# A change to a kernel

A Trainium2 kernel in raw Bass. Each change is traced through the code before it is run; then its result is given, and at the end why.

## The inputs

From the reference program:

~~~python
kernel_name = 'mk_adaln_attn_ffn_d1_seqx_r4_61bf44'
~~~

The reference program's inputs, by name, type and shape:

~~~text
x: float32 [32, 64, 256]
itok_B_0_7: int32 [32]
itok_B_0_8: int32 [32]
L0_cond_weight: float32 [8, 256, 256]
L0_cond_bias: float32 [8, 256]
L0_attn_Wq: float32 [256, 256]
L0_attn_bq: float32 [256]
L0_attn_Wk: float32 [256, 256]
L0_attn_bk: float32 [256]
L0_attn_Wv: float32 [256, 256]
L0_attn_bv: float32 [256]
L0_attn_Wo: float32 [256, 256]
L0_attn_bo: float32 [256]
L0_attn_alpha: float32 [16, 5]
L0_attn_phi: float32 [16, 5]
L0_attn_temperature: float32 [1]
L0_attn_gamma: float32 [256]
L0_attn_beta: float32 [256]
L0_cond2_W1: float32 [10, 256, 64]
L0_cond2_b1: float32 [10, 64]
L0_cond2_W2: float32 [10, 64, 256]
L0_cond2_b2: float32 [10, 256]
L0_cond2_gamma: float32 [10, 256]
L0_cond2_beta: float32 [10, 256]
L0_ffn_wf: float32 [256, 256]
L0_ffn_uf: float32 [256, 256]
L0_ffn_bf: float32 [256]
L0_ffn_wi: float32 [256, 256]
L0_ffn_ui: float32 [256, 256]
L0_ffn_bi: float32 [256]
L0_ffn_wc: float32 [256, 256]
L0_ffn_uc: float32 [256, 256]
L0_ffn_bc: float32 [256]
L0_ffn_wo: float32 [256, 256]
L0_ffn_uo: float32 [256, 256]
L0_ffn_bo: float32 [256]
L0_ffn_in_c: float32 [256]
~~~

## The kernel

This version passes the check below.

~~~python
import math
from contextlib import ExitStack
import concourse.bass as bass
from concourse import mybir
P = 128
F32 = mybir.dt.float32
I32 = mybir.dt.int32
ALU = mybir.AluOpType
ACT = mybir.ActivationFunctionType
B, L, D = 32, 64, 256
KC = D // P
H, HD = 16, 16
GB = 8
NG = B // GB
NT = GB * L
HC = H // KC
NP = H // 2
PC = NP // KC
TB = 2
TC = GB // TB
NTILE = KC * TC
A = 64
NF = 5
FREQS = (31.0, 37.0, 41.0, 43.0, 47.0)
NSUB, NLANG = 8, 10
EPS_LN, EPS_W = 1e-5, 1e-10
GATES = 3
WC_COLS = KC * D + KC
WA_COLS = KC * A + 3 * KC
W2_COLS = D + 1
TURN_BITS = 20
TURN = float(1 << TURN_BITS)
PI_LOW = 3.1415925
ROUND = 1.5 * 2.0 ** 23
TWO_PI_HI = 6.28125
TWO_PI_LO = 2 * math.pi - TWO_PI_HI
C_BQ, C_BK, C_BO, C_GAMMA, C_BETA, C_BOUT = 0, 2, 4, 6, 8, 10
C_TEMP, C_EPS = 12, 13
C_ALPHA = 14
C_PHI = C_ALPHA + NP * NF
C_COLS = C_PHI + NP * NF
LINKS = 11
REC_SLOT = 5
UNITS = 2 * NF + 1
WEIGHTED_AT = {1: 4, 4: 5, 7: 6}
TILE_AT = {1: 0, 2: 1, 3: 2, 4: 3}
SINES_AT = {1: 6, 4: 7, 6: 8}
WEIGHTS_AT = {2: 5, 5: 6, 7: 7}
def wait(eng, sem, value):
    if not (isinstance(value, int) and value <= 0):
        eng.wait_ge(sem, value)
def build(nc, x_in, ids_in, small_in, cond_in, down_in, up_in, wq_in, wk_in, wv_in, bv_in, wo_in,
          gate_w_in, gate_u_in, gate_b_in, c0_in, c0t_in, wout_in, uout_in, eye_in, out):
    with ExitStack() as ctx:
        def sb(name, shape, dt=F32):
            return ctx.enter_context(nc.sbuf_tensor(name, shape, dt))
        def pb(name, shape, dt=F32):
            return ctx.enter_context(nc.psum_tensor(name, shape, dt))
        def sem(name):
            return ctx.enter_context(nc.semaphore(name))
        ids = sb("ids", [1, 2 * B], I32)
        small = sb("small", [P, C_COLS])
        wq = sb("wq", [P, KC, D])
        wk = sb("wk", [P, KC, D])
        wv = sb("wv", [P, KC, 2, P])
        bv = sb("bv", [P, P])
        wo = sb("wo", [P, KC, D])
        gate_w = sb("gate_w", [P, KC, 2, GATES * P])
        gate_u = sb("gate_u", [P, KC, 2, GATES * P])
        gate_b = sb("gate_b", [P, GATES * P])
        wout = sb("wout", [P, KC, D])
        uout = sb("uout", [P, KC, D])
        eye = sb("eye", [P, P])
        mean_w = sb("mean_w", [P, P])
        pair_ones = sb("pair_ones", [P, 32])
        qs = sb("qs", [P, 4])
        bqs = sb("bqs", [P, KC])
        phase = sb("phase", [P, NP * NF])
        turns = sb("turns", [P, NP * NF])
        xg = sb("xg", [P, KC, NT])
        wc = sb("wc", [P, GB, WC_COLS])
        yT = sb("yT", [P, KC, NT])
        qT = sb("qT", [P, KC, NT])
        kT = sb("kT", [P, KC, NT])
        qm = sb("qm", [P, KC, GB, 2, PC, L])
        vz = sb("vz", [P, GB, NP, 32])
        sc = sb("sc", [P, NP, GB, L])
        ang = sb("ang", [P, 2, NF, NT], I32)
        att = sb("att", [P, KC, NT])
        rden = sb("rden", [P, NT])
        xr = sb("xr", [P, KC, NT])
        wa = sb("wa", [P, GB, WA_COLS])
        w2 = sb("w2", [A, GB, W2_COLS])
        oT = sb("oT", [P, KC, NT])
        sq = sb("sq", [P, KC, NT])
        rstd = sb("rstd", [P, NT])
        x1g = sb("x1g", [P, KC, NT])
        hT = sb("hT", [A, GB, L])
        zT = sb("zT", [P, KC, NT])
        x1_dram = nc.dram_tensor("x1_kept", (NG, P, KC, NT), F32, kind="Internal").ap()
        x1_all = qm[:].rearrange("p c b u k n -> p (c b u k n)").rearrange("p (o g n) -> p o g n", o=2, g=NG)[:, 0]
        go_all = sb("go_all", [P, NG, KC, NT])
        cst = sb("cst", [P, P])
        cT = sb("cT", [P, KC, L])
        pre = sb("pre", [P, GATES * P])
        gat = sb("gat", [P, GATES * P])
        fc = sb("fc", [P, 2, P])
        hoc = sb("hoc", [P, KC, L])
        pf = pb("pf", [P, KC, NT])
        pr = pb("pr", [P, KC, NT])
        ps = pb("ps", [P, NT])
        pnum = pb("pnum", [P, NT])
        pden = pb("pden", [P, NT])
        pgate = pb("pgate", [P, NT])
        pgates = (pgate[:, 0:GATES * P], pr[:, 0, 0:GATES * P])
        pct = pr[:, 1, 0:P]
        small_in_s, front_in, attention_in, rest_in = sem("small_in"), sem("front_in"), sem("attention_in"), sem("rest_in")
        ids_s, setup_pool, setup_dve = sem("ids_loaded"), sem("setup_pool"), sem("setup_dve")
        setup_link, rest_link = sem("setup_link"), sem("rest_link")
        x_loaded, wc_loaded, xr_loaded, wa_loaded = sem("x_loaded"), sem("wc_loaded"), sem("xr_loaded"), sem("wa_loaded")
        rest_free = sem("rest_free")
        cond_done, y_ready, q_done, q_ready = sem("cond_done"), sem("y_ready"), sem("q_done"), sem("q_ready")
        qm_loaded = [sem(f"qm_loaded{c}") for c in range(KC)]
        k_done, k_ready, v_done, v_ready = sem("k_done"), sem("k_ready"), sem("v_done"), sem("v_ready")
        s_done, s_copied = sem("s_done"), sem("s_copied")
        angle_raw, angle_ready, sine_ready = sem("angle_raw"), sem("angle_ready"), sem("sine_ready")
        score_part, score_ready, w_ready = sem("score_part"), sem("score_ready"), sem("w_ready")
        pv_done, att_part, att_ready = sem("pv_done"), sem("att_part"), sem("att_ready")
        o_done, o_ready = sem("o_done"), sem("o_ready")
        mean_done, dev_ready, sq_ready = sem("mean_done"), sem("dev_ready"), sem("sq_ready")
        var_done, std_ready = sem("var_done"), sem("std_ready")
        x1_ready, x1_kept, down_done, h_ready = sem("x1_ready"), sem("x1_kept"), sem("down_done"), sem("h_ready")
        up_done, x2_ready, z_ready = sem("up_done"), sem("x2_ready"), sem("z_ready")
        go_done, go_kept = sem("go_done"), sem("go_kept")
        gate_done, pre_ready, gate_ready, cell = sem("gate_done"), sem("pre_ready"), sem("gate_ready"), sem("cell")
        c_ready, ct_done, ct_ready = sem("c_ready"), sem("ct_done"), sem("ct_ready")
        x1_loaded = sem("x1_loaded")
        hoc_done, hoc_ready = sem("hoc_done"), sem("hoc_ready")
        tail_sum, tail_tanh, tail_out, stored = sem("tail_sum"), sem("tail_tanh"), sem("tail_out"), sem("stored")
        front_consts = ((wq, wq_in), (wk, wk_in))
        attention_consts = ((wv, wv_in), (bv, bv_in), (wo, wo_in), (eye, eye_in))
        rest_consts = ((wout, wout_in), (gate_w, gate_w_in), (gate_u, gate_u_in), (gate_b, gate_b_in), (cst, c0_in),
                       (cT, c0t_in), (uout, uout_in))
        block = ctx.enter_context(nc.Block())
        def scal(col):
            return small[:, col:col + 1]
        def by_batch(ap):
            return ap.rearrange("p (b n) -> p b n", b=GB)
        def rounds(eng, step, first=True):
            if first:
                step(0, rest=False, attention=True, front=True)
            with eng.Fori(1, NG - 1) as i:
                step(i, rest=True, attention=True, front=True)
            step(NG - 1, rest=True, attention=True, front=False)
            step(NG, rest=True, attention=False, front=False)
        @block.sync
        def _(sp):
            def load_front(g):
                sp.dma_start(xg[:], x_in[bass.ds(g, 1)].rearrange("a p c n -> p (a c) n")).then_inc(x_loaded, 16)
                for b in range(GB):
                    s = sp.value_load(ids[0:1, bass.ds(g * GB + b, 1)], min_val=0, max_val=NSUB - 1)
                    sp.dma_start(wc[:, b, :], cond_in[bass.ds(s, 1)].rearrange("a p n -> p (a n)")).then_inc(wc_loaded, 16)
            def load_rest(g):
                sp.dma_start(xr[:], x_in[bass.ds(g, 1)].rearrange("a p c n -> p (a c) n")).then_inc(xr_loaded, 16)
                for b in range(GB):
                    s = sp.value_load(ids[0:1, bass.ds(g * GB + (B + b), 1)], min_val=0, max_val=NLANG - 1)
                    sp.dma_start(wa[:, b, :], down_in[bass.ds(s, 1)].rearrange("a p n -> p (a n)")).then_inc(wa_loaded, 16)
                    sp.dma_start(w2[:, b, :], up_in[bass.ds(s, 1)].rearrange("a p n -> p (a n)")).then_inc(wa_loaded, 16)
            def spread_q(g):
                sp.wait_ge(q_ready, g + 1)
                for c in range(KC):
                    for h in range(HC):
                        r = slice(HD * h, HD * h + HD)
                        sp.dma_start(qm[r, c, :, h % 2, h // 2, :], by_batch(qT[r, c, :])).then_inc(qm_loaded[c], 16)
            sp.dma_start(ids[:, :], ids_in).then_inc(ids_s, 16)
            sp.dma_start(small[:], small_in).then_inc(small_in_s, 16)
            sp.wait_ge(ids_s, 16)
            load_front(0)
            for consts, loaded in ((front_consts, front_in), (attention_consts, attention_in), (rest_consts, rest_in)):
                for dst, src in consts:
                    sp.dma_start(dst[:], src).then_inc(loaded, 16)
            sp.wait_ge(setup_pool, 6)
            spread_q(0)
            def step(i, rest, attention, front):
                if front:
                    sp.wait_ge(y_ready, i + 1)
                    load_front(i + 1)
                if rest:
                    sp.wait_ge(rest_free, i)
                    load_rest(i - 1)
                if front:
                    spread_q(i + 1)
            rounds(sp, step)
            sp.wait_ge(s_done, NG * NTILE)
            sp.wait_ge(x1_kept, 16 * NG)
            sp.dma_start(x1_all.rearrange("p g (c n) -> p g c n", c=KC), x1_dram.rearrange("g p c n -> p g c n")).then_inc(x1_loaded, 16)
            with sp.Fori(0, NG) as g:
                sp.wait_ge(tail_out, g + 1)
                sp.dma_start(out[bass.ds(g, 1)].rearrange("a p c n -> p (a c) n"),
                             go_all[:, bass.ds(g, 1), :, :].rearrange("p a c n -> p (a c) n")).then_inc(stored, 16)
            sp.wait_ge(stored, 16 * NG)
        @block.gpsimd
        def _(pool):
            pool.memset(qm[:], 0.0).then_inc(setup_pool, 1)
            pool.memset(mean_w[:], 1.0 / D).then_inc(setup_pool, 1)
            pool.memset(pair_ones[:], 0.0).then_inc(setup_pool, 1)
            pool.memset(vz[:], 0.0).then_inc(setup_pool, 1)
            pool.wait_ge(setup_pool, 4)
            pool.memset(pair_ones[0:L, 0:HD], 1.0).then_inc(setup_pool, 1)
            pool.memset(pair_ones[L:P, HD:2 * HD], 1.0).then_inc(setup_pool, 1)
            pool.wait_ge(setup_pool, 6)
            pool.sem_inc(rest_free, 1)
            with pool.Fori(0, NG) as g:
                pool.wait_ge(x1_ready, g + 1)
                pool.dma_start(x1_dram[bass.ds(g, 1)].rearrange("a p c n -> p (a c) n"), x1g[:]).then_inc(x1_kept, 16)
        @block.tensor
        def _(pe):
            def project(dst, w, src):
                for oc in range(KC):
                    for kc in range(KC):
                        mm = pe.matmul(dst[:, oc, :], w[:, kc, oc * P:(oc + 1) * P], src[:, kc, :],
                                       start=(kc == 0), stop=(kc == KC - 1))
                return mm
            def average(dst, src):
                for kc in range(KC):
                    mm = pe.matmul(dst, mean_w[:, :], src[:, kc, :], start=(kc == 0), stop=(kc == KC - 1))
                return mm
            def condition(g, batches):
                if batches[0] == 0:
                    pe.wait_ge(x_loaded, g * 16 + 16)
                    pe.wait_ge(wc_loaded, g * (16 * GB) + 16 * GB)
                for b in batches:
                    for oc in range(KC):
                        for kc in range(KC):
                            mm = pe.matmul(pf[:, oc, b * L:(b + 1) * L], wc[:, b, kc * D + oc * P:kc * D + (oc + 1) * P],
                                           xg[:, kc, b * L:(b + 1) * L], start=(kc == 0), stop=(kc == KC - 1))
                if batches[-1] == GB - 1:
                    mm.then_inc(cond_done, 1)
            def queries(g):
                pe.wait_ge(y_ready, g + 1)
                project(pf, wq, yT).then_inc(q_done, 1)
            def keys(g):
                pe.wait_ge(q_ready, g + 1)
                project(pf, wk, yT).then_inc(k_done, 1)
            def values(g):
                pe.wait_ge(k_ready, g + 1)
                pvw = pf[:].rearrange("p c (b n) -> p (c b) n", n=P)
                for b in range(GB):
                    for kc in range(KC):
                        for u in range(2):
                            mm = pe.matmul(pvw[u * L:(u + 1) * L, b, :], yT[:, kc, b * L:(b + 1) * L], wv[:, kc, u, :],
                                           start=(kc == 0), stop=(kc == KC - 1))
                mm.then_inc(v_done, 1)
            def scores(g, tiles):
                for t in tiles:
                    c = t // TC
                    if t % TC == 0:
                        pe.wait_ge(k_ready, g + 1)
                        pe.wait_ge(qm_loaded[c], g * (16 * HC) + 16 * HC)
                    wait(pe, s_copied, g * NTILE + t)
                    for n in range(TB):
                        b = (t % TC) * TB + n
                        for u in range(2):
                            mm = pe.matmul(ps[u * L:(u + 1) * L, n * PC * L:(n + 1) * PC * L],
                                           kT[:, c, b * L:(b + 1) * L], qm[:, c, b, u, :, :], start=True, stop=True)
                    mm.then_inc(s_done, 1)
            def weighted(g, p):
                m = slice(32 * (p % PC), 32 * (p % PC) + 32)
                pe.wait_ge(w_ready, g * NP + (p + 1))
                if p == 0:
                    pe.wait_ge(v_ready, g + 1)
                if p % PC == 0:
                    wait(pe, att_ready, g * KC + p // PC)
                for b in range(GB):
                    pe.matmul(pnum[m, b * L:(b + 1) * L], vz[:, b, p, :], sc[:, p, b, :], start=True, stop=True)
                pe.matmul(pden[m, :], pair_ones[:, :], sc[:, p, :, :], start=True, stop=True).then_inc(pv_done, 1)
            def output_projection(g):
                pe.wait_ge(att_ready, g * KC + KC)
                project(pr, wo, att).then_inc(o_done, 1)
            def mean(g, n):
                pe.wait_ge((o_ready, x2_ready)[n], g + 1)
                average(pr[:, 0, :], oT).then_inc(mean_done, 1)
            def variance(g, n):
                pe.wait_ge(sq_ready, g * 2 + (n + 1))
                average(pr[:, 1, :], sq).then_inc(var_done, 1)
            def adapter_down(g):
                pe.wait_ge(x1_ready, g + 1)
                pe.wait_ge(wa_loaded, g * (32 * GB) + 32 * GB)
                for b in range(GB):
                    for kc in range(KC):
                        mm = pe.matmul(pr[0:A, 0, b * L:(b + 1) * L], wa[:, b, kc * A:(kc + 1) * A],
                                       x1g[:, kc, b * L:(b + 1) * L], start=(kc == 0), stop=(kc == KC - 1))
                mm.then_inc(down_done, 1)
            def adapter_up(g):
                pe.wait_ge(h_ready, g + 1)
                for b in range(GB):
                    for oc in range(KC):
                        mm = pe.matmul(pr[:, oc, b * L:(b + 1) * L], w2[:, b, oc * P:(oc + 1) * P], hT[:, b, :],
                                       start=True, stop=True)
                mm.then_inc(up_done, 1)
            def input_gates(g, t):
                for kc in range(KC):
                    for u in range(2):
                        pe.matmul(pgates[t % 2][u * L:(u + 1) * L, :], zT[:, kc, t * L:(t + 1) * L],
                                  gate_w[:, kc, u, :], start=(kc == 0), stop=False)
            def state_gates(g, t):
                wait(pe, ct_ready, g * GB + t)
                for kc in range(KC):
                    for u in range(2):
                        mm = pe.matmul(pgates[t % 2][u * L:(u + 1) * L, :], cT[:, kc, :], gate_u[:, kc, u, :],
                                       start=False, stop=(kc == KC - 1))
                mm.then_inc(gate_done, 1)
            def state_transposed(g, t):
                pe.wait_ge(c_ready, g * GB + (t + 1))
                pe.transpose(pct, cst[:, :], eye[:, :]).then_inc(ct_done, 1)
            def output_part(g):
                project(pf, wout, zT).then_inc(go_done, 1)
            condition(0, range(GB))
            pe.wait_ge(front_in, 16 * len(front_consts))
            queries(0)
            keys(0)
            scores(0, range(TC))
            pe.wait_ge(attention_in, 16 * len(attention_consts))
            pe.wait_ge(setup_pool, 6)
            def step(i, rest, attention, front):
                r, a, f = i - 1, i, i + 1
                half = GB // 2
                if rest:
                    pe.wait_ge(rest_in, 16 * len(rest_consts))
                if rest:
                    weighted(r, NP - 1)
                if attention:
                    values(a)
                    scores(a, range(TC, TC + TC // 2))
                if rest:
                    output_projection(r)
                if attention:
                    scores(a, range(TC + TC // 2, NTILE))
                if rest:
                    mean(r, 0)
                if front:
                    pe.wait_ge(v_ready, a + 1)
                    condition(f, range(half))
                if rest:
                    variance(r, 0)
                if front:
                    condition(f, range(half, GB))
                if attention:
                    weighted(a, 0)
                if front:
                    queries(f)
                if rest:
                    adapter_down(r)
                if attention:
                    weighted(a, 1)
                if rest:
                    adapter_up(r)
                if front:
                    keys(f)
                if rest:
                    mean(r, 1)
                if attention:
                    weighted(a, 2)
                if rest:
                    variance(r, 1)
                if attention:
                    weighted(a, 3)
                if rest:
                    pe.wait_ge(z_ready, r + 1)
                    input_gates(r, 0)
                for t in range(GB):
                    if rest:
                        state_gates(r, t)
                        if t + 1 < GB:
                            input_gates(r, t + 1)
                        if t == 0:
                            output_part(r)
                    if attention and t in WEIGHTED_AT:
                        weighted(a, WEIGHTED_AT[t])
                    if front and t in TILE_AT:
                        scores(f, [TILE_AT[t]])
                    if rest:
                        state_transposed(r, t)
                if rest:
                    pe.wait_ge(ct_ready, r * GB + GB)
                    pe.wait_ge(go_kept, r + 1)
            rounds(pe, step)
            for oc in range(KC):
                for kc in range(KC):
                    mm = pe.matmul(pr[:, oc, 0:L], uout[:, kc, oc * P:(oc + 1) * P], cT[:, kc, :],
                                   start=(kc == 0), stop=(kc == KC - 1))
            mm.then_inc(hoc_done, 1)
        @block.scalar
        def _(act):
            def queries(g):
                act.wait_ge(q_done, g + 1)
                for c in range(KC):
                    op = act.activation(qT[:, c, :], pf[:, c, :], ACT.Identity, scale=qs[:, 0:1], bias=bqs[:, c:c + 1])
                op.then_inc(q_ready, 1)
            def keys(g):
                act.wait_ge(k_done, g + 1)
                for c in range(KC):
                    op = act.activation(kT[:, c, :], pf[:, c, :], ACT.Identity, bias=scal(C_BK + c))
                op.then_inc(k_ready, 1)
            def copy_scores(g, tiles):
                for t in tiles:
                    c, b = t // TC, (t % TC) * TB
                    act.wait_ge(s_done, g * NTILE + (t + 1))
                    act.activation(sc[:, c * PC:(c + 1) * PC, b:b + TB, :].rearrange("p k b n -> p b k n"),
                                   ps[:, :].rearrange("p (b k n) -> p b k n", b=TB, k=PC), ACT.Copy).then_inc(s_copied, 1)
            def sines(g, p):
                act.wait_ge(angle_ready, g * NP + (p + 1))
                a = ang[:, p % 2, :, :].rearrange("p f n -> p (f n)")
                act.activation(a.bitcast(F32), a, ACT.Sin, scale=2 * PI_LOW / TURN, bias=qs[:, 3:4]).then_inc(sine_ready, 1)
            def weights(g, p):
                act.wait_ge(score_ready, g * NP + (p + 1))
                w = sc[:, p, :, :].rearrange("p b n -> p (b n)")
                act.activation(w, w, ACT.Sigmoid).then_inc(w_ready, 1)
            def output_bias(g):
                act.wait_ge(o_done, g + 1)
                for c in range(KC):
                    op = act.activation(oT[:, c, :], pr[:, c, :], ACT.Identity, bias=scal(C_BO + c))
                op.then_inc(o_ready, 1)
            def squares(g, n):
                act.wait_ge(dev_ready, g * 2 + (n + 1))
                act.activation(sq[:], oT[:], ACT.Square).then_inc(sq_ready, 1)
            def deviation(g, n):
                act.wait_ge(var_done, g * 2 + (n + 1))
                act.activation(rstd[:, :], pr[:, 1, :], ACT.Sqrt, bias=scal(C_EPS)).then_inc(std_ready, 1)
            def keep_output_part(g):
                act.wait_ge(go_done, g + 1)
                act.activation(go_all[:, bass.ds(g, 1), :, :].rearrange("p a c n -> p (a c n)"),
                               pf[:].rearrange("p c n -> p (c n)"), ACT.Copy).then_inc(go_kept, 1)
            def gates(g, t):
                act.wait_ge(pre_ready, g * GB + (t + 1))
                act.activation(gat[:, 0:2 * P], pre[:, 0:2 * P], ACT.Sigmoid).then_inc(gate_ready, 1)
                act.activation(gat[:, 2 * P:3 * P], pre[:, 2 * P:3 * P], ACT.Tanh).then_inc(gate_ready, 1)
            act.wait_ge(small_in_s, 16)
            act.wait_ge(setup_dve, 1)
            queries(0)
            keys(0)
            copy_scores(0, range(TC))
            sines(0, 0)
            def step(i, rest, attention, front):
                r, a, f = i - 1, i, i + 1
                for s in range(REC_SLOT):
                    if rest and s == 4:
                        deviation(r, 1)
                    if attention:
                        sines(a, s + 1)
                    if attention and s == 0:
                        copy_scores(a, range(TC, TC + TC // 2))
                    if rest and s == 0:
                        output_bias(r)
                    if attention and s == 0:
                        copy_scores(a, range(TC + TC // 2, NTILE))
                    if rest and s == 1:
                        squares(r, 0)
                        deviation(r, 0)
                    if front and s == 2:
                        queries(f)
                    if front and s == 3:
                        keys(f)
                    if rest and s == 3:
                        squares(r, 1)
                    if attention:
                        weights(a, s)
                for t in range(GB):
                    if rest:
                        gates(r, t)
                        if t == 0:
                            keep_output_part(r)
                    if front and t in TILE_AT:
                        copy_scores(f, [TILE_AT[t]])
                    s = SINES_AT.get(t)
                    if s is not None and attention and s < NP:
                        sines(a, s)
                    if s == NP and front:
                        sines(f, 0)
                    if attention and t in WEIGHTS_AT:
                        weights(a, WEIGHTS_AT[t])
            rounds(act, step)
            act.wait_ge(hoc_done, 1)
            for c in range(KC):
                act.activation(hoc[:, c, :], pr[:, c, 0:L], ACT.Identity, bias=scal(C_BOUT + c)).then_inc(hoc_ready, 1)
            with act.Fori(0, NG) as g:
                act.wait_ge(tail_sum, g * KC + KC)
                go = go_all[:, bass.ds(g, 1), :, :].rearrange("p a c n -> p (a c n)")
                act.activation(go, go, ACT.Tanh).then_inc(tail_tanh, 1)
        @block.vector
        def _(dve):
            done = [0]
            def setup(ins):
                done[0] += 1
                ins.then_inc(setup_link, 1)
                dve.wait_ge(setup_link, done[0])
            dve.wait_ge(small_in_s, 16)
            setup(dve.scalar_tensor_tensor(out=qs[:, 1:2], in0=scal(C_TEMP), scalar=-1.0, in1=scal(C_TEMP), op0=ALU.mult,
                                           op1=ALU.max))
            setup(dve.tensor_scalar(qs[:, 1:2], qs[:, 1:2], 0.1, None, ALU.add))
            setup(dve.reciprocal(qs[:, 2:3], qs[:, 1:2]))
            setup(dve.tensor_scalar(qs[:, 0:1], qs[:, 2:3], 1.0 / math.sqrt(HD), None, ALU.mult))
            setup(dve.memset(qs[:, 3:4], -PI_LOW))
            setup(dve.tensor_scalar(bqs[:, :], small[:, C_BQ:C_BQ + KC], qs[:, 0:1], None, ALU.mult))
            phi = small[:, C_PHI:C_PHI + NP * NF]
            setup(dve.tensor_scalar(turns[:, :], phi, 1 / (2 * math.pi), ROUND, ALU.mult, ALU.add))
            setup(dve.tensor_scalar(turns[:, :], turns[:, :], ROUND, None, ALU.subtract))
            setup(dve.scalar_tensor_tensor(out=phase[:, :], in0=turns[:, :], scalar=-TWO_PI_HI, in1=phi,
                                           op0=ALU.mult, op1=ALU.add))
            setup(dve.scalar_tensor_tensor(out=phase[:, :], in0=turns[:, :], scalar=-TWO_PI_LO, in1=phase[:, :],
                                           op0=ALU.mult, op1=ALU.add))
            dve.tensor_scalar(phase[:, :], phase[:, :], TURN / (2 * math.pi), TURN / 2, ALU.mult,
                              ALU.add).then_inc(setup_dve, 1)
            dve.wait_ge(setup_dve, 1)
            dve.wait_ge(setup_pool, 6)
            def conditioned(g):
                dve.wait_ge(cond_done, g + 1)
                for c in range(KC):
                    bias = wc[:, :, KC * D + c:KC * D + c + 1].to_broadcast([P, GB, L])
                    op = dve.tensor_tensor(by_batch(yT[:, c, :]), by_batch(pf[:, c, :]), bias, ALU.add)
                op.then_inc(y_ready, 1)
            def values(g):
                dve.wait_ge(v_done, g + 1)
                vw = pf[:].rearrange("p c (b k d) -> p (c b) k d", k=NP, d=HD)
                for u in range(2):
                    r = slice(u * L, (u + 1) * L)
                    bias = bv[r, :].rearrange("p (o k d) -> p o k d", o=1, d=HD).to_broadcast([L, GB, NP, HD])
                    op = dve.tensor_tensor(vz[r, :, :, u * HD:(u + 1) * HD], vw[r], bias, ALU.add)
                op.then_inc(v_ready, 1)
            def pair(p):
                return sc[:, p, :, :].rearrange("p b n -> p (b n)")
            def angle(g, p, f):
                if f == 0:
                    if p % PC == 0:
                        dve.wait_ge(s_copied, g * NTILE + TC * (p // PC + 1))
                    wait(dve, score_ready, g * NP + (p - 1))
                dve.tensor_scalar(ang[:, p % 2, f, :], pair(p), TURN / FREQS[f],
                                  phase[:, p * NF + f:p * NF + f + 1], ALU.mult, ALU.add).then_inc(angle_raw, 1)
            def angles(g, p):
                for f in range(NF):
                    angle(g, p, f)
            def wrap(g, p):
                dve.wait_ge(angle_raw, g * (NP * NF) + NF * (p + 1))
                a = ang[:, p % 2, :, :].rearrange("p f n -> p (f n)")
                dve.tensor_scalar(a, a, (1 << TURN_BITS) - 1, None, ALU.bitwise_and).then_inc(angle_ready, 1)
            def next_angles(g, p, k):
                if k < NF:
                    angle(g, p, k)
                else:
                    wrap(g, p)
            def add_sine(g, p, f):
                amp = scal(C_ALPHA + p * NF + f)
                sine = ang[:, p % 2, f, :].bitcast(F32)
                if f == 0:
                    dve.wait_ge(sine_ready, g * NP + (p + 1))
                    dve.tensor_scalar(pair(p), sine, amp, None, ALU.mult).then_inc(score_part, 1)
                    return
                dve.wait_ge(score_part, g * (NP * (NF - 1)) + (p * (NF - 1) + f))
                op = dve.scalar_tensor_tensor(out=pair(p), in0=sine, scalar=amp, in1=pair(p), op0=ALU.mult, op1=ALU.add)
                op.then_inc(score_ready if f == NF - 1 else score_part, 1)
            def divided(g, c):
                n = g * (2 * KC) + 2 * c
                dve.wait_ge(pv_done, g * NP + PC * (c + 1))
                dve.tensor_scalar(rden[:, :], pden[:, :], EPS_W, None, ALU.add).then_inc(att_part, 1)
                dve.wait_ge(att_part, n + 1)
                dve.reciprocal(rden[:, :], rden[:, :]).then_inc(att_part, 1)
                dve.wait_ge(att_part, n + 2)
                dve.tensor_tensor(att[:, c, :], pnum[:, :], rden[:, :], ALU.mult).then_inc(att_ready, 1)
                dve.wait_ge(att_ready, g * KC + (c + 1))
            links = [0]
            def link(g, ins):
                links[0] += 1
                ins.then_inc(rest_link, 1)
                dve.wait_ge(rest_link, g * LINKS + links[0])
            def less_mean(g, n):
                dve.wait_ge(mean_done, g * 2 + (n + 1))
                for c in range(KC):
                    op = dve.tensor_tensor(oT[:, c, :], oT[:, c, :], pr[:, 0, :], ALU.subtract)
                op.then_inc(dev_ready, 1)
            def reciprocal_deviation(g, n):
                dve.wait_ge(dev_ready, g * 2 + (n + 1))
                dve.wait_ge(std_ready, g * 2 + (n + 1))
                link(g, dve.reciprocal(rstd[:, :], rstd[:, :]))
            def residual(g):
                reciprocal_deviation(g, 0)
                dve.wait_ge(xr_loaded, g * 16 + 16)
                for c in range(KC):
                    link(g, dve.scalar_tensor_tensor(out=oT[:, c, :], in0=oT[:, c, :], scalar=scal(C_GAMMA + c),
                                                     in1=rstd[:, :], op0=ALU.mult, op1=ALU.mult))
                for c in range(KC):
                    op = dve.scalar_tensor_tensor(out=x1g[:, c, :], in0=oT[:, c, :], scalar=scal(C_BETA + c),
                                                  in1=xr[:, c, :], op0=ALU.add, op1=ALU.add)
                op.then_inc(x1_ready, 1)
            def hidden(g):
                dve.wait_ge(down_done, g + 1)
                link(g, dve.tensor_tensor(hT[:], by_batch(pr[0:A, 0, :]), w2[:, :, D:D + 1].to_broadcast([A, GB, L]), ALU.add))
                dve.tensor_scalar(hT[:], hT[:], 0.0, None, ALU.max).then_inc(h_ready, 1)
            def of_language(c, k):
                col = KC * A + KC * k + c
                return wa[:, :, col:col + 1].to_broadcast([P, GB, L])
            def adapted(g):
                dve.wait_ge(up_done, g + 1)
                dve.wait_ge(x1_ready, g + 1)
                for c in range(KC):
                    link(g, dve.tensor_tensor(oT[:, c, :], x1g[:, c, :], pr[:, c, :], ALU.add))
                for c in range(KC):
                    op = dve.tensor_tensor(by_batch(oT[:, c, :]), by_batch(oT[:, c, :]), of_language(c, 0), ALU.add)
                op.then_inc(x2_ready, 1)
                dve.wait_ge(x2_ready, g + 1)
            def modulated(g):
                reciprocal_deviation(g, 1)
                for c in range(KC):
                    link(g, dve.tensor_tensor(oT[:, c, :], oT[:, c, :], rstd[:, :], ALU.mult))
                for c in range(KC):
                    link(g, dve.tensor_tensor(by_batch(oT[:, c, :]), by_batch(oT[:, c, :]), of_language(c, 1), ALU.mult))
                for c in range(KC):
                    op = dve.tensor_tensor(by_batch(zT[:, c, :]), by_batch(oT[:, c, :]), of_language(c, 2), ALU.add)
                op.then_inc(z_ready, 1)
                dve.wait_ge(z_ready, g + 1)
                dve.wait_ge(x1_kept, g * 16 + 16)
                dve.sem_inc(rest_free, 1)
            def gate_sum(g, t):
                dve.wait_ge(gate_done, g * GB + (t + 1))
                dve.tensor_tensor(pre[:, :], pgates[t % 2], gate_b[:, :], ALU.add).then_inc(pre_ready, 1)
            def cell_step(g, t):
                dve.wait_ge(gate_ready, g * (2 * GB) + (2 * t + 1))
                dve.tensor_tensor(fc[:, 0, :], gat[:, 0:P], cst[:, :], ALU.mult).then_inc(cell, 1)
                dve.wait_ge(gate_ready, g * (2 * GB) + (2 * t + 2))
                dve.tensor_tensor(fc[:, 1, :], gat[:, P:2 * P], gat[:, 2 * P:3 * P], ALU.mult).then_inc(cell, 1)
                dve.wait_ge(cell, g * (2 * GB) + (2 * t + 2))
                dve.tensor_tensor(cst[:, :], fc[:, 0, :], fc[:, 1, :], ALU.add).then_inc(c_ready, 1)
            def state_copy(g, t):
                dve.wait_ge(ct_done, g * GB + (t + 1))
                dve.tensor_copy(cT[:].rearrange("p c n -> p (c n)"), pct).then_inc(ct_ready, 1)
            conditioned(0)
            angles(0, 0)
            wrap(0, 0)
            def step(i, rest, attention, front):
                r, a, f = i - 1, i, i + 1
                links[0] = 0
                for s in range(REC_SLOT):
                    if attention:
                        angles(a, s + 1)
                        wrap(a, s + 1)
                    if rest and s == 0:
                        divided(r, KC - 1)
                    if rest and s == 1:
                        less_mean(r, 0)
                    if attention and s == 1:
                        values(a)
                    if front and s == 2:
                        conditioned(f)
                    if rest and s == 2:
                        residual(r)
                    if rest and s == 3:
                        adapted(r)
                    if attention and s == 4:
                        divided(a, 0)
                    if attention:
                        for k in range(NF - 1):
                            add_sine(a, s, k)
                    if rest and s == 2:
                        hidden(r)
                    if rest and s == 3:
                        less_mean(r, 1)
                    if rest and s == 4:
                        modulated(r)
                    if attention:
                        add_sine(a, s, NF - 1)
                for n in range(UNITS * (NP - REC_SLOT)):
                    s, k = REC_SLOT + n // UNITS, n % UNITS
                    t, part = n // 4, n % 4
                    if rest and t < GB:
                        if part == 0:
                            gate_sum(r, t)
                        if part == 2:
                            cell_step(r, t)
                        if part == 3:
                            state_copy(r, t)
                    if k <= NF and s + 1 < NP and attention:
                        next_angles(a, s + 1, k)
                    if k <= NF and s + 1 == NP and front:
                        next_angles(f, 0, k)
                    if k > NF and attention:
                        add_sine(a, s, k - NF - 1)
                assert not rest or links[0] == LINKS, links[0]
            rounds(dve, step)
            dve.wait_ge(hoc_ready, KC)
            dve.wait_ge(x1_loaded, 16)
            with dve.Fori(0, NG) as g:
                for c in range(KC):
                    go = go_all[:, bass.ds(g, 1), c, :].rearrange("p a (t n) -> p (a t) n", n=L)
                    dve.tensor_tensor(go, go, hoc[:, c:c + 1, :].to_broadcast([P, GB, L]), ALU.add).then_inc(tail_sum, 1)
                dve.wait_ge(tail_tanh, g + 1)
                go = go_all[:, bass.ds(g, 1), :, :].rearrange("p a c n -> p (a c n)")
                x1 = x1_all[:, bass.ds(g, 1), :].rearrange("p a n -> p (a n)")
                dve.tensor_tensor(go, go, x1, ALU.add).then_inc(tail_out, 1)
_OUT = (NG, P, KC, NT)
def kernel(**inputs):
    import numpy as np
    import concourse.bacc as bacc
    from concourse.bass_utils import run_bass_kernel_spmd
    a = {k: np.asarray(v) for k, v in inputs.items()}
    def chunked(w):
        o, i = w.shape
        return w.T.reshape(i // P, P, o).transpose(1, 0, 2)
    def cols(v):
        return v.reshape(KC, P).T
    x = a["x"].reshape(NG, NT, KC, P).transpose(0, 3, 2, 1)
    ids = np.concatenate([a["itok_B_0_7"], a["itok_B_0_8"]]).reshape(1, 2 * B)
    rows = np.concatenate([a["L0_attn_temperature"], np.full(1, EPS_LN, np.float32)])
    def by_pair(v):
        v = v.reshape(NP, 2, NF).transpose(1, 0, 2).reshape(2, 1, NP * NF)
        return np.broadcast_to(v, (2, L, NP * NF)).reshape(P, NP * NF)
    small = np.concatenate([cols(a["L0_attn_bq"]), cols(a["L0_attn_bk"]), cols(a["L0_attn_bo"]), cols(a["L0_attn_gamma"]),
                            cols(a["L0_attn_beta"]), cols(a["L0_ffn_bo"]), np.broadcast_to(rows, (P, rows.size)),
                            by_pair(a["L0_attn_alpha"]), by_pair(a["L0_attn_phi"])], axis=1)
    cond = a["L0_cond_weight"].transpose(0, 2, 1).reshape(NSUB, KC, P, D).transpose(0, 2, 1, 3).reshape(NSUB, P, KC * D)
    cond = np.concatenate([cond, a["L0_cond_bias"].reshape(NSUB, KC, P).transpose(0, 2, 1)], axis=2)
    down = a["L0_cond2_W1"].reshape(NLANG, KC, P, A).transpose(0, 2, 1, 3).reshape(NLANG, P, KC * A)
    down = np.concatenate([down] + [a["L0_cond2_" + n].reshape(NLANG, KC, P).transpose(0, 2, 1) for n in ("b2", "gamma", "beta")], axis=2)
    up = np.concatenate([a["L0_cond2_W2"], a["L0_cond2_b1"][:, :, None]], axis=2)
    wv = chunked(a["L0_attn_Wv"]).reshape(P, KC, NP, 2, HD).transpose(0, 1, 3, 2, 4).reshape(P, KC, 2, P)
    bv = a["L0_attn_bv"].reshape(NP, 2, HD).transpose(1, 0, 2).reshape(2, 1, P)
    def gate_cols(ws):
        w = np.stack([chunked(w).reshape(P, KC, 2, P) for w in ws], axis=3)
        return w.reshape(P, KC, 2, GATES * P)
    gate_b = np.stack([a["L0_ffn_" + n].reshape(2, P) for n in ("bf", "bi", "bc")], axis=1).reshape(2, 1, GATES * P)
    arrays = {
        "x": x, "ids": ids, "small": small, "cond": cond, "down": down, "up": up,
        "wq": chunked(a["L0_attn_Wq"]), "wk": chunked(a["L0_attn_Wk"]), "wv": wv,
        "bv": np.broadcast_to(bv, (2, L, P)).reshape(P, P), "wo": chunked(a["L0_attn_Wo"]),
        "gate_w": gate_cols([a["L0_ffn_" + n] for n in ("wf", "wi", "wc")]),
        "gate_u": gate_cols([a["L0_ffn_" + n] for n in ("uf", "ui", "uc")]),
        "gate_b": np.broadcast_to(gate_b, (2, L, GATES * P)).reshape(P, GATES * P),
        "c0": np.broadcast_to(a["L0_ffn_in_c"].reshape(2, 1, P), (2, L, P)).reshape(P, P),
        "c0t": np.broadcast_to(cols(a["L0_ffn_in_c"])[:, :, None], (P, KC, L)),
        "wout": chunked(a["L0_ffn_wo"]), "uout": chunked(a["L0_ffn_uo"]), "eye": np.eye(P, dtype=np.float32),
    }
    nc = bacc.Bacc("TRN2", target_bir_lowering=False, num_devices=1)
    feeds, args = {}, []
    for name, v in arrays.items():
        v = np.ascontiguousarray(v)
        feeds[f"in_{name}"] = v
        args.append(nc.dram_tensor(f"in_{name}", v.shape, mybir.dt.from_np(v.dtype), kind="ExternalInput").ap())
    args.append(nc.dram_tensor("out_t", _OUT, F32, kind="ExternalOutput").ap())
    build(nc, *args)
    r = run_bass_kernel_spmd(nc, [feeds], core_ids=[0])
    got = r.results[0]["out_t"]
    return got.transpose(0, 3, 2, 1).reshape(B, L, D)
~~~

## The check

Each version is built for the chip and then run in the instruction-level simulator with its race detector on. The run must end, and the outputs must be finite and agree with the reference within bounds. A version can fail by a data race, a semaphore race, a deadlock, NaN or inf, wrong values, a read of memory that it has not written, or a refusal by the build. The simulator fills memory that was never written with NaN and refuses most reads of bytes that still belong to an earlier tile.

## Change 1, to the kernel above

~~~diff
--- before.py
+++ after.py
@@ -16,6 +16,9 @@
 HC = H // KC
 NP = H // 2
 PC = NP // KC
+QB = GB // 2
+HV = HD + 1
+NCH = NP // 2
 TB = 2
 TC = GB // TB
 NTILE = KC * TC
@@ -72,7 +75,6 @@
         uout = sb("uout", [P, KC, D])
         eye = sb("eye", [P, P])
         mean_w = sb("mean_w", [P, P])
-        pair_ones = sb("pair_ones", [P, 32])
         qs = sb("qs", [P, 4])
         bqs = sb("bqs", [P, KC])
         phase = sb("phase", [P, NP * NF])
@@ -83,11 +85,12 @@
         qT = sb("qT", [P, KC, NT])
         kT = sb("kT", [P, KC, NT])
         qm = sb("qm", [P, KC, GB, 2, PC, L])
-        vz = sb("vz", [P, GB, NP, 32])
+        vz = sb("vz", [P, GB, NP, 2, HV])
         sc = sb("sc", [P, NP, GB, L])
         ang = sb("ang", [P, 2, NF, NT], I32)
         att = sb("att", [P, KC, NT])
-        rden = sb("rden", [P, NT])
+        rden = sb("rden", [P, 2 * QB * 2])
+        atq = sb("atq", [P, NCH, 2, QB, 2 * HD])
         xr = sb("xr", [P, KC, NT])
         wa = sb("wa", [P, GB, WA_COLS])
         w2 = sb("w2", [A, GB, W2_COLS])
@@ -109,8 +112,7 @@
         pf = pb("pf", [P, KC, NT])
         pr = pb("pr", [P, KC, NT])
         ps = pb("ps", [P, NT])
-        pnum = pb("pnum", [P, NT])
-        pden = pb("pden", [P, NT])
+        pav = [pb(f"pav{i}", [P, NT]) for i in range(2)]
         pgate = pb("pgate", [P, NT])
         pgates = (pgate[:, 0:GATES * P], pr[:, 0, 0:GATES * P])
         pct = pr[:, 1, 0:P]
@@ -126,6 +128,7 @@
         angle_raw, angle_ready, sine_ready = sem("angle_raw"), sem("angle_ready"), sem("sine_ready")
         score_part, score_ready, w_ready = sem("score_part"), sem("score_ready"), sem("w_ready")
         pv_done, att_part, att_ready = sem("pv_done"), sem("att_part"), sem("att_ready")
+        at_done, at_ready = sem("at_done"), sem("at_ready")
         o_done, o_ready = sem("o_done"), sem("o_ready")
         mean_done, dev_ready, sq_ready = sem("mean_done"), sem("dev_ready"), sem("sq_ready")
         var_done, std_ready = sem("var_done"), sem("std_ready")
@@ -179,7 +182,7 @@
             for consts, loaded in ((front_consts, front_in), (attention_consts, attention_in), (rest_consts, rest_in)):
                 for dst, src in consts:
                     sp.dma_start(dst[:], src).then_inc(loaded, 16)
-            sp.wait_ge(setup_pool, 6)
+            sp.wait_ge(setup_pool, 5)
             spread_q(0)
             def step(i, rest, attention, front):
                 if front:
@@ -203,12 +206,11 @@
         def _(pool):
             pool.memset(qm[:], 0.0).then_inc(setup_pool, 1)
             pool.memset(mean_w[:], 1.0 / D).then_inc(setup_pool, 1)
-            pool.memset(pair_ones[:], 0.0).then_inc(setup_pool, 1)
             pool.memset(vz[:], 0.0).then_inc(setup_pool, 1)
-            pool.wait_ge(setup_pool, 4)
-            pool.memset(pair_ones[0:L, 0:HD], 1.0).then_inc(setup_pool, 1)
-            pool.memset(pair_ones[L:P, HD:2 * HD], 1.0).then_inc(setup_pool, 1)
-            pool.wait_ge(setup_pool, 6)
+            pool.wait_ge(setup_pool, 3)
+            for u in range(2):
+                pool.memset(vz[u * L:(u + 1) * L, :, :, u, HD:HV].rearrange("p b k o -> p (b k) o"), 1.0).then_inc(setup_pool, 1)
+            pool.wait_ge(setup_pool, 5)
             pool.sem_inc(rest_free, 1)
             with pool.Fori(0, NG) as g:
                 pool.wait_ge(x1_ready, g + 1)
@@ -265,17 +267,27 @@
                                            kT[:, c, b * L:(b + 1) * L], qm[:, c, b, u, :, :], start=True, stop=True)
                     mm.then_inc(s_done, 1)
             def weighted(g, p):
-                m = slice(32 * (p % PC), 32 * (p % PC) + 32)
                 pe.wait_ge(w_ready, g * NP + (p + 1))
                 if p == 0:
                     pe.wait_ge(v_ready, g + 1)
-                if p % PC == 0:
-                    wait(pe, att_ready, g * KC + p // PC)
+                if p % 2 == 0:
+                    wait(pe, att_ready, g * NCH + (p // 2 - 1))
+                out = pav[p // 2 % 2]
                 for b in range(GB):
-                    pe.matmul(pnum[m, b * L:(b + 1) * L], vz[:, b, p, :], sc[:, p, b, :], start=True, stop=True)
-                pe.matmul(pden[m, :], pair_ones[:, :], sc[:, p, :, :], start=True, stop=True).then_inc(pv_done, 1)
+                    r = slice(b % 2 * L, b % 2 * L + L)
+                    col = (p % 2 * QB + b // 2) * 2 * HV
+                    mm = pe.matmul(out[r, col:col + 2 * HV], sc[:, p, b, :], vz[:, b, p, :, :].rearrange("p u d -> p (u d)"),
+                                   start=True, stop=True)
+                mm.then_inc(pv_done, 1)
+            def turned(g):
+                pe.wait_ge(att_ready, g * NCH + NCH)
+                for c in range(KC):
+                    for q in range(QB):
+                        mm = pe.transpose(pr[:, c, q * P:(q + 1) * P],
+                                          atq[:, :, :, q, :].rearrange("p k e d -> p (k e) d")[:, c * PC:(c + 1) * PC, :], eye[:, :])
+                    mm.then_inc(at_done, 1)
             def output_projection(g):
-                pe.wait_ge(att_ready, g * KC + KC)
+                pe.wait_ge(at_ready, g * KC + KC)
                 project(pr, wo, att).then_inc(o_done, 1)
             def mean(g, n):
                 pe.wait_ge((o_ready, x2_ready)[n], g + 1)
@@ -321,7 +333,7 @@
             keys(0)
             scores(0, range(TC))
             pe.wait_ge(attention_in, 16 * len(attention_consts))
-            pe.wait_ge(setup_pool, 6)
+            pe.wait_ge(setup_pool, 5)
             def step(i, rest, attention, front):
                 r, a, f = i - 1, i, i + 1
                 half = GB // 2
@@ -333,9 +345,11 @@
                     values(a)
                     scores(a, range(TC, TC + TC // 2))
                 if rest:
-                    output_projection(r)
+                    turned(r)
                 if attention:
                     scores(a, range(TC + TC // 2, NTILE))
+                if rest:
+                    output_projection(r)
                 if rest:
                     mean(r, 0)
                 if front:
@@ -416,6 +430,10 @@
                 act.wait_ge(score_ready, g * NP + (p + 1))
                 w = sc[:, p, :, :].rearrange("p b n -> p (b n)")
                 act.activation(w, w, ACT.Sigmoid).then_inc(w_ready, 1)
+            def turned(g):
+                for c in range(KC):
+                    act.wait_ge(at_done, g * KC + (c + 1))
+                    act.activation(att[:, c, :], pr[:, c, :], ACT.Copy).then_inc(at_ready, 1)
             def output_bias(g):
                 act.wait_ge(o_done, g + 1)
                 for c in range(KC):
@@ -451,9 +469,11 @@
                     if attention and s == 0:
                         copy_scores(a, range(TC, TC + TC // 2))
                     if rest and s == 0:
-                        output_bias(r)
+                        turned(r)
                     if attention and s == 0:
                         copy_scores(a, range(TC + TC // 2, NTILE))
+                    if rest and s == 0:
+                        output_bias(r)
                     if rest and s == 1:
                         squares(r, 0)
                         deviation(r, 0)
@@ -512,7 +532,7 @@
             dve.tensor_scalar(phase[:, :], phase[:, :], TURN / (2 * math.pi), TURN / 2, ALU.mult,
                               ALU.add).then_inc(setup_dve, 1)
             dve.wait_ge(setup_dve, 1)
-            dve.wait_ge(setup_pool, 6)
+            dve.wait_ge(setup_pool, 5)
             def conditioned(g):
                 dve.wait_ge(cond_done, g + 1)
                 for c in range(KC):
@@ -525,7 +545,7 @@
                 for u in range(2):
                     r = slice(u * L, (u + 1) * L)
                     bias = bv[r, :].rearrange("p (o k d) -> p o k d", o=1, d=HD).to_broadcast([L, GB, NP, HD])
-                    op = dve.tensor_tensor(vz[r, :, :, u * HD:(u + 1) * HD], vw[r], bias, ALU.add)
+                    op = dve.tensor_tensor(vz[r, :, :, u, 0:HD], vw[r], bias, ALU.add)
                 op.then_inc(v_ready, 1)
             def pair(p):
                 return sc[:, p, :, :].rearrange("p b n -> p (b n)")
@@ -558,15 +578,19 @@
                 dve.wait_ge(score_part, g * (NP * (NF - 1)) + (p * (NF - 1) + f))
                 op = dve.scalar_tensor_tensor(out=pair(p), in0=sine, scalar=amp, in1=pair(p), op0=ALU.mult, op1=ALU.add)
                 op.then_inc(score_ready if f == NF - 1 else score_part, 1)
-            def divided(g, c):
-                n = g * (2 * KC) + 2 * c
-                dve.wait_ge(pv_done, g * NP + PC * (c + 1))
-                dve.tensor_scalar(rden[:, :], pden[:, :], EPS_W, None, ALU.add).then_inc(att_part, 1)
+            def divided(g, k):
+                n = g * (2 * NCH) + 2 * k
+                units = pav[k % 2][:, 0:2 * QB * 2 * HV].rearrange("p (h d) -> p h d", d=HV)
+                dve.wait_ge(pv_done, g * NP + 2 * (k + 1))
+                dve.tensor_scalar(rden[:, :], units[:, :, HD:HV].rearrange("p h o -> p (h o)"), EPS_W, None,
+                                  ALU.add).then_inc(att_part, 1)
                 dve.wait_ge(att_part, n + 1)
                 dve.reciprocal(rden[:, :], rden[:, :]).then_inc(att_part, 1)
                 dve.wait_ge(att_part, n + 2)
-                dve.tensor_tensor(att[:, c, :], pnum[:, :], rden[:, :], ALU.mult).then_inc(att_ready, 1)
-                dve.wait_ge(att_ready, g * KC + (c + 1))
+                dve.tensor_tensor(atq[:, k, :, :, :].rearrange("p e q (u d) -> p (e q u) d", u=2), units[:, :, 0:HD],
+                                  rden[:, :].rearrange("p (h o) -> p h o", o=1).to_broadcast([P, 2 * QB * 2, HD]),
+                                  ALU.mult).then_inc(att_ready, 1)
+                dve.wait_ge(att_ready, g * NCH + (k + 1))
             links = [0]
             def link(g, ins):
                 links[0] += 1
@@ -643,7 +667,7 @@
                         angles(a, s + 1)
                         wrap(a, s + 1)
                     if rest and s == 0:
-                        divided(r, KC - 1)
+                        divided(r, NCH - 1)
                     if rest and s == 1:
                         less_mean(r, 0)
                     if attention and s == 1:
@@ -654,7 +678,7 @@
                         residual(r)
                     if rest and s == 3:
                         adapted(r)
-                    if attention and s == 4:
+                    if attention and s == 3:
                         divided(a, 0)
                     if attention:
                         for k in range(NF - 1):
@@ -667,9 +691,13 @@
                         modulated(r)
                     if attention:
                         add_sine(a, s, NF - 1)
+                if attention:
+                    divided(a, 1)
                 for n in range(UNITS * (NP - REC_SLOT)):
                     s, k = REC_SLOT + n // UNITS, n % UNITS
                     t, part = n // 4, n % 4
+                    if attention and s == NP - 1 and k == NF + 1:
+                        divided(a, 2)
                     if rest and t < GB:
                         if part == 0:
                             gate_sum(r, t)
~~~

### Trace

1. The diff, in order.
 - Constants: QB=4, HV=17, NCH=4.
 - SBUF: `pair_ones` removed; `vz` becomes [P,8,8,2,17]; `rden` becomes [P,16]; `atq` [P,4,2,4,32] is new.
 - PSUM: `pnum` and `pden` are replaced by `pav[0]` and `pav[1]`, one bank each.
 - Semaphores: `at_done` and `at_ready` are new; every `setup_pool` target of 6 becomes 5.
 - Pool: ones go into column HD of `vz`, after a wait for 3.
 - PE: `weighted` swaps operands; `turned` is new; `output_projection` waits on `at_ready` and moves behind the last scores.
 - ACT: `turned` copies `pr` to `att`; `output_bias` moves later.
 - DVE: `values` writes `vz[..., u, 0:HD]`; `divided` now runs per chunk of two pairs, at four places.

2. Space. PSUM is pf 2 + pr 2 + ps 1 + pav 2 + pgate 1 = 8 banks, as before. SBUF per partition was about 204,656 bytes. The changes are vz +512, rden -1,984, atq +4,096 and pair_ones -128, net +2,496, giving about 207,152. The Trainium skill's SBUF page puts the usable space at about 208 KiB = 212,992 bytes. It fits, with more than 5 KiB to spare.

3. Pool setup. Memsets of qm, mean_w and vz give 3; `pool.wait_ge(setup_pool, 3)` orders the zeroing of `vz` before the ones. Two more give 5. All consumers wait for 5, the full total, so no partial count can satisfy them. Rows u*64..u*64+63 get 1.0 at [.., u, 16]; the other u block in those rows stays 0. `values` writes only 0:16, so the ones survive every group.

4. Operands of `weighted`. `sc[:, p, b, :]` is [128 (u,key), 64 query], stationary; `vz[:, b, p]` is [128, 34], moving. The output is [64 query, 34], on partitions 0..63 or 64..127 by b%2. Columns run from (p%2*4 + b//2)*34; the last is 7*34+34 = 272, under 512. Column 16 of each 17 is the sum of weights of one head: numerator and denominator are both right. Every matmul has start and stop, so clearing the bank's written bits loses no data, and nothing accumulates.

5. Does `divided` read the same layout? `units` has h = (e,q,u), 16 blocks of 17, all written on all 128 partitions by the pair of calls. The output `"p e q (u d) -> p (e q u) d"` has strides u 16, q 32, e 128, which merge exactly. `rden` is 16 wide and is broadcast over 16. The ADD reads 16 PSUM elements at step 17. Each DVE instruction has at most one tensor from PSUM, which is legal. The grouping `"p h o -> p (h o)"` has o of size 1 and keeps step 17.

6. Does the transpose restore channels? `atq[:, :, :, q, :]` has k stride 256 and e stride 128, so (k e) merges to 8 pairs of stride 128. Slice c*4..c*4+3 with d of 32 gives 128 columns: row 32*(pair%4)+16u+d of chunk c, the old order of `att` and what `wo` expects. Output columns are q*128 + (b%2)*64 + query = b*64 + query. The values agree. The input is a 3-D pattern, [128,4,32], against a 2-D output; both cover 128x128, and a free-dimension pattern of two steps is encodable. `scores` already feeds a matmul 3-D moving data, but `transpose` had only 2-D input before. Whether the builder's own shape check minds is not shown.

7. Reuse of `pav`. Chunk k uses pav[k%2] and must follow `divided` of chunk k-2, which brings att_ready to g*4+k-1. The wait is `g * NCH + (p // 2 - 1)`, the same number. For g=0, k=0 and 1 give -1 and 0, skipped by `wait`. For g=1, k=0 it is 3: group 0's chunk 2. For k=1 it is 4: group 0's chunk 3. While DVE reads one bank, PE writes the other; `pv_done` at g*8+2(k+1) covers both pairs of the chunk.

8. The att_part counts: two per chunk, eight per group, n = g*8+2k. Order on DVE is chunks 0,1,2 in step a and 3 in the next step before chunk 0 of the next group, so counts rise without gaps. Each rden write follows the previous multiply by `dve.wait_ge(att_ready, g * NCH + (k + 1))`.

9. Does `divided(a,0)` at s=3 overwrite `atq` under `turned(r)`? DVE passed `less_mean(r,0)` at s=1, which waits for `mean_done`; on PE that matmul follows `turned(r)` and `output_projection(r)`, and PE matmuls complete in program order. It is closed by `dve.wait_ge(mean_done, ...)`.

10. `pr` and `att`. At the end of the former step PE waits `ct_ready` r*8 complete, after DVE's last `gate_sum` and `state_copy`, so `turned` may write `pr`. `at_done` rises once per c; ACT reads bank c only then, while PE may write the other bank. `output_projection` waits `at_ready` g*2+2 before touching `pr` or reading `att`. The next overwriting of `att` follows later `at_done`, so the old projection has completed.

11. Deadlock at s=0. PE: weighted(r,7), values(a), scores 4,5, turned(r), scores 6,7, projection. ACT: sines(a,1), copies 4,5, turned(r), copies 6,7, bias. DVE: angles and wrap 1, divided(r,3), which needs only weighted(r,7). Scores 6 waits for six copies, all placed before ACT's `turned`. The orders match.

12. Deadlock at s=3. `divided(a,0)` needs weighted(a,1). Before it on PE are condition(f) (v_ready from s=1), queries(f) (y_ready from s=2) and adapter_down(r) (x1_ready from s=2). w_ready for pair 1 follows add_sine at s=1. All precede s=3; step 0 has fewer conditions.

13. `divided(a,1)` stands after `modulated(r)`; weighted(a,3) needs sq_ready for variance(r,1), from less_mean(r,1) at s=3, and weights(a,3). It is reached. `divided(a,2)` is at n=22+6=28, before gate_sum(r,7). It needs weighted(a,5), at PE t=4; state copies through t=6 are already issued, and score_ready for pair 5 came at s=5. weighted(a,4) at t=1 needs only chunk 0, weighted(a,6) at t=7 only chunk 1. In step NG only divided(r,3) runs. No cycle.

14. Rewriting of `vz` and `sc`. values(a) on DVE waits `v_done`, after weighted(r,7) on PE; copies of tiles 4..7 wait `s_done`, also after it. Copies of tiles 0..3 of f follow weighted(a,0..3). `eye` is covered by `attention_in` before the rounds.

15. Weighing. No race, cycle or layout fault was found. The riskiest new access is the reuse of `atq` and `pav` across groups, closed by the `mean_done` wait and `wait(pe, att_ready, g * NCH + (p // 2 - 1))`. What remains is a builder check on the 3-D transpose input. The forecast is a pass.

Verdict before the run: it passes the check (chance of passing: 85 in 100).

### Result

The version was refused by the build.

~~~text
AssertionError: matmul: the stationary operand (lhsT) lowers to [[1024, 128], [128, 4], [1, 32]], which must be a [K, M] pattern with exactly one free dimension (got 3 dims including the partition dim); slice or rearrange lhsT so its free dims merge (the compiler back end: "RHS AP can only have one free dimension")
  line 401, in _: rounds(pe, step)
  line 156, in rounds: step(i, rest=True, attention=True, front=True)
  line 348, in step: turned(r)
  line 286, in turned: mm = pe.transpose(pr[:, c, q * P:(q + 1) * P],
~~~

## Trying a fix

The message refuses the transpose in `turned`: its input `atq` is the stationary operand, and that may have one free dimension. `atq` is [P, NCH, 2, QB, 2 * HD], a row of 4*2*4*32 = 1024 elements. For fixed q, (k e) merges to step QB*32 = 128, so `c * PC:(c + 1) * PC` gives [[1024, 128], [128, 4], [1, 32]]. The four runs of 32 cannot merge, because q lies between pair and channel. Step 6 judged only whether the pattern was encodable. A repair can make 128 channels of one q contiguous. Putting q outermost in `atq` does so; ordering `pav` blocks (q, e, u) as well keeps the multiply in `divided` within three free dimensions. `weighted` has stationary `sc[:, p, b, :]`, already one dimension of step 1; no other printed place has the slip.

~~~diff
--- before.py
+++ after.py
@@ -91,5 +91,5 @@
         att = sb("att", [P, KC, NT])
         rden = sb("rden", [P, 2 * QB * 2])
-        atq = sb("atq", [P, NCH, 2, QB, 2 * HD])
+        atq = sb("atq", [P, QB, NCH, 4 * HD])
         xr = sb("xr", [P, KC, NT])
         wa = sb("wa", [P, GB, WA_COLS])
@@ -276,5 +276,5 @@
                 for b in range(GB):
                     r = slice(b % 2 * L, b % 2 * L + L)
-                    col = (p % 2 * QB + b // 2) * 2 * HV
+                    col = (b // 2 * 2 + p % 2) * 2 * HV
                     mm = pe.matmul(out[r, col:col + 2 * HV], sc[:, p, b, :], vz[:, b, p, :, :].rearrange("p u d -> p (u d)"),
                                    start=True, stop=True)
@@ -285,5 +285,5 @@
                     for q in range(QB):
                         mm = pe.transpose(pr[:, c, q * P:(q + 1) * P],
-                                          atq[:, :, :, q, :].rearrange("p k e d -> p (k e) d")[:, c * PC:(c + 1) * PC, :], eye[:, :])
+                                          atq[:, q, 2 * c:2 * c + 2, :].rearrange("p k n -> p (k n)"), eye[:, :])
                     mm.then_inc(at_done, 1)
             def output_projection(g):
@@ -588,6 +588,7 @@
                 dve.reciprocal(rden[:, :], rden[:, :]).then_inc(att_part, 1)
                 dve.wait_ge(att_part, n + 2)
-                dve.tensor_tensor(atq[:, k, :, :, :].rearrange("p e q (u d) -> p (e q u) d", u=2), units[:, :, 0:HD],
-                                  rden[:, :].rearrange("p (h o) -> p h o", o=1).to_broadcast([P, 2 * QB * 2, HD]),
+                dve.tensor_tensor(atq[:, :, k, :].rearrange("p q (h d) -> p q h d", d=HD),
+                                  units[:, :, 0:HD].rearrange("p (q h) d -> p q h d", q=QB),
+                                  rden[:, :].rearrange("p (q h o) -> p q h o", q=QB, o=1).to_broadcast([P, QB, 4, HD]),
                                   ALU.mult).then_inc(att_ready, 1)
                 dve.wait_ge(att_ready, g * NCH + (k + 1))
~~~

For each q and c the input is now 2*64 = 128 adjacent elements, one free dimension, in the channel order pair, head, d that `wo` expects. Columns of `pav` still end at 272, `atq` keeps 1024 elements, and no semaphore count moves. The new risk is the multiply, whose output is written with steps 256, 16 and 1: at most three free dimensions, which should be encodable. A second fault may have been hidden by the refusal, but the recounted waits show none. Chance of passing: 87 in 100.

The patched version passed the check.

The run confirms that the build takes the new operand and the new multiply, and that the values agree; the patched version was not run on a chip. The patch cures the fault for the check and gives up nothing of the change. "Step 6 judged only whether the pattern was encodable" is false: it also recounted the channel order and left the builder's shape check open.

## Why change 1 failed

Outside the DoubleRow modes, a stationary operand must lower to a pattern with exactly one free dimension, which is the build's own rule, stated in its message. It reaches a transpose because the Trainium skill's TensorE page gives `in.T @ identity`, so the data is the stationary side. Before the change `output_projection` read `att` straight from the multiply in `divided`, and the transpose's input was `cst[:, :]`, a plain 2-D tile.

On a chip. The build refuses this version, so no program exists and nothing reaches a chip.

The trace in hindsight. The forecast of the trace was wrong. Step 6 reached the very operand and then excused it: "a free-dimension pattern of two steps is encodable", with "`scores` already feeds a matmul 3-D moving data" as support. That precedent fails twice. It is the wrong operand: in `scores` the 3-D operand is `qm[:, c, b, u, :, :]`, the moving side, while the stationary side is `kT[:, c, b * L:(b + 1) * L]`. It is also not a two-step pattern: in `qm` the last two dimensions, PC and L, are adjacent and whole, so they merge into one run of 256 elements.

In the kernel before the change every stationary operand has one free dimension, so nothing supported the new form. Step 15 named this check as what remained, yet kept the pass at 85.

The SBUF total of 207,152 bytes, the semaphore counts of steps 7 and 8 and n = 28 in step 13 recount correctly. The patched version keeps all three and passes.

To carry over. When a change feeds the input of `transpose` or the stationary operand of a matmul from a sliced or rearranged buffer, write out the lowered steps and check that the free dimensions merge into one. A multi-step pattern that passes as the moving operand is no evidence for the stationary one.
